# A change to a kernel

A Trainium2 kernel in raw Bass. Each change is traced through the code before it is run; then its result is given, and at the end why.

## The inputs

The reference program's inputs, by name, type and shape:

~~~text
x: float32 [128, 128, 256]
ctx_1024: float32 [128, 128, 256]
mask_BxSxS2_ik1: int32 [128, 128, 128]
L0_attn_w_q: float32 [16, 64, 256]
L0_attn_w_k: float32 [16, 64, 256]
L0_attn_w_v: float32 [16, 64, 256]
L0_attn_w_o: float32 [1024, 256]
L0_xattn_Wq: float32 [256, 256]
L0_xattn_bq: float32 [256]
L0_xattn_Wk: float32 [256, 256]
L0_xattn_bk: float32 [256]
L0_xattn_Wv: float32 [256, 256]
L0_xattn_bv: float32 [256]
L0_xattn_Wo: float32 [256, 256]
L0_xattn_bo: float32 [256]
L0_ffn_router_w0: float32 [256, 32]
L0_ffn_wg0: float32 [32, 256, 128]
L0_ffn_wu0: float32 [32, 256, 128]
L0_ffn_wd0: float32 [32, 128, 256]
L0_ffn_router_w1: float32 [256, 32]
L0_ffn_wg1: float32 [32, 256, 128]
L0_ffn_wu1: float32 [32, 256, 128]
L0_ffn_wd1: float32 [32, 128, 256]
~~~

## The kernel

This version passes the check below. Parts that the changes do not touch are left out, as marked.

~~~python
import math
from contextlib import ExitStack
import concourse.bass as bass
from concourse import mybir
F32 = mybir.dt.float32
F32R = mybir.dt.float32r
BF16 = mybir.dt.bfloat16
I32 = mybir.dt.int32
U32 = mybir.dt.uint32
ALU = mybir.AluOpType
ACT = mybir.ActivationFunctionType
AX = mybir.AxisListType
P = 128
D = 256
KC = D // P
H, DH = 16, 64
# ... lines 17 to 19 left out
XD = D // XH
XPC = P // XD
XHALF = XPC // 2
GH = 4
NG = H // GH
# ... lines 25 to 32 left out
class When:
# ... lines 34 to 36 left out
    def live(self, lag):
        return not isinstance(self.u, int) or self.first <= self.item(lag) < self.last
    def item(self, lag):
        return self.u * self.n + (self.p - lag - self.base)
    def slot(self, lag):
        return (self.p - lag) % self.n
    def among(self, lag, n):
        return isinstance(self.u, int) and self.item(lag) < self.first + n
    def two(self, lag):
        return (self.p - lag) % 2
    def pair(self, lag):
        return self.u * (self.n // 2) + (self.p - lag) // 2
    def pair_slot(self, lag):
        return (self.p - lag) // 2 % 2
# ... lines 51 to 67 left out
def spread(ap, axis, n):
# ... lines 69 to 71 left out
    return a.broadcast_to(shape)
# ... lines 73 to 92 left out
def decoder_layer(nc, xT, x, cT, mask, wq, wk, wv, wo, xwq, xbq, xwk, xbk, xwv, xbv, xwo, xbo,
                  r0, g0, u0, d0, r1, g1, u1, d1, out):
    NB = x.shape[0]
    N = NB * P
    TILES = NB * TOPK + E
# ... lines 98 to 108 left out
    with keep:
# ... lines 110 to 117 left out
        weight = tile(keep, "weight", [P, NB, SLOTS])
# ... lines 119 to 137 left out
        def first_half(eng, half):
            if half:
                eng.wait_ge(moe_in, 2 * CHUNK_LOAD)
            for piece in range(PIECES):
                for c in (0, 1):
                    load_piece(eng, 0, half * HALF + c * CHUNK, CHUNK, piece)
        def tiles_with(b):
            return min(2 * (b + 1) + E, TILES)
        with ExitStack() as one:
# ... lines 147 to 159 left out
            xbv_s, xbo_s = sb("xbv_s", [P, D]), sb("xbo_s", [P, D])
# ... lines 161 to 167 left out
            xT_s = sb("xT_s", [P, KC, 2, P])
            xT_p = [[sb(f"xT{p}{h}", [P, KC, 2, P], F32R) for h in "hl"] for p in (0, 1)]
            x_s = [sb(f"x{p}", [P, D]) for p in (0, 1)]
            cT_s = [sb(f"cT{p}", [P, KC, P]) for p in (0, 1)]
            mask_s = [sb(f"mask{p}", [P, P], I32) for p in (0, 1)]
            xmask = [sb(f"xmask{p}", [P, P]) for p in (0, 1)]
            xqT = [sb(f"xqT{p}", [P, KC, P]) for p in (0, 1)]
            xkD = sb("xkD", [P, 2, KC, XHALF, P])
            xvD = [sb(f"xvD{p}", [P, KC * 2, XHALF * (4 * XD + XD)]) for p in (0, 1)]
            xprob = [sb(f"xprob{p}", [P, GH, P]) for p in (0, 1)]
            probT, xprobT = sb("probT", [P, GH, P]), sb("xprobT", [P, GH, P])
            negmax = [sb(f"negmax{p}", [P, GH]) for p in (0, 1)]
            xnegmax = [sb(f"xnegmax{p}", [P, GH]) for p in (0, 1)]
            total = [sb(f"total{p}", [P, GH]) for p in (0, 1)]
            xtotal = [sb(f"xtotal{p}", [P, GH]) for p in (0, 1)]
            inv, xinv = sb("inv", [P, GH]), sb("xinv", [P, GH])
            yT, xyT = sb("yT", [P, PAIRS, P]), sb("xyT", [P, KC, P])
            yT_p = [sb(f"yT{h}", [P, PAIRS, P], F32R) for h in "hl"]
            sum1, sum2 = sb("sum1", [P, D]), sb("sum2", [P, D])
# ... lines 187 to 193 stand in the diff
            x1T, x2T = sb("x1T", [P, KC, P]), sb("x2T", [P, KC, P])
            top8, top8i = sb("top8", [P, NGRP, 8]), sb("top8i", [P, NGRP, 8], U32)
            below = sb("below", [P, NE + NGRP])
            soft = below
            soft_sum, soft_inv = sb("soft_sum", [P, NGRP]), sb("soft_inv", [P, NGRP])
            choice = [sb(f"choice{p}", [P, NGRP, TOPK]) for p in (0, 1)]
            hot = sb("hot", [P, NGRP, TOPK, E])
            hot_b = sb("hot_b", [P, NGRP, E], BF16)
            hot_rank = hot
            rank_b = sb("rank_b", [P, SLOTS])
            place = [sb(f"place{p}", [P, SLOTS], I32) for p in (0, 1)]
            xrow = [sb(f"xrow{p}", [P, SLOTS, ROW]) for p in (0, 1)]
            blocks, first, beyond, rank_first, new_first, step_first, rows_of = (
                sb(n, [P, NGRP, E]) for n in ("blocks", "first", "beyond", "rank_first", "new_first", "step_first", "rows_of"))
            opened, free_block, same_group = (sb(n, [P, NGRP, 1 + E]) for n in ("opened", "free_block", "same_group"))
            opens = opened[:, :, 1:1 + E]
            SC, T, XT, PV, JB = banks[0:2], banks[2], banks[3], banks[4], banks[5:8]
            SELF, CROSS = slice(0, 2 * P), slice(2 * P, 3 * P)
# ... lines 212 to 214 left out
            weights_in = sem("weights_in")
            consts = sem("consts")
            cleared = sem("cleared")
            xT_in = sem("xT_in")
# ... lines 219 to 227 left out
            mixed, xmixed = sem("mixed"), sem("xmixed")
# ... lines 229 to 236 left out
                sem(n) for n in ("filled", "open_step", "first_ready", "rows_of_ready"))
            inv_ready, xinv_ready = sem("inv_ready"), sem("xinv_ready")
            place_step, norm1_step, norm2_step, var_ready, rsqrt_ready, route_step, weigh_step = (
                sem(n) for n in ("place_step", "norm1_step", "norm2_step", "var_ready", "rsqrt_ready", "route_step", "weigh_step"))
            W_IN = 12 * 16
            PLACED = 16 * SLOTS
            SCATTERS = [(), (), (0, 1), (2, 3)]
            CLEAR = 16 * NGRP
            FIRST_CLEAR, LEAD = -1, 5
            def clear_to(i):
                if i < FIRST_CLEAR:
                    return 0
                n = i - FIRST_CLEAR + 1
                return min(8 * min(n, LEAD) + 2 * max(n - LEAD, 0), TILES)
            def clears_for(b):
                n = 0
                while clear_to(FIRST_CLEAR + n - 1) < tiles_with(b):
                    n += 1
                return n
            staged = [sem(f"staged{p}") for p in (0, 1)]
            split_first, split_high, split_low = sem("split_first"), sem("split_high"), sem("split_low")
            HIGH_DONE = [(split_first, 1), (split_first, 3), (split_high, 1), (split_high, 2)]
            LOW_DONE = [(split_first, 2), (split_first, 4), (split_low, 1), (split_low, 2)]
            split_weights = (wq_s, wk_s, wv_s, wo_s)
            xk_others, xk_ready = sem("xk_others"), sem("xk_ready")
            x_high, x_split, y_high, y_split = sem("x_high"), sem("x_split"), sem("y_high"), sem("y_split")
            def pipeline(eng, iteration):
                for i in range(-4, NB + 5):
                    iteration(at(i, 4, 0, NB))
            def key_slot(b):
                return (0, 1, 0, 2)[b % 4]
            PASSES = ((0, 0), (0, 1), (1, 0))
            def products(name):
                return JB[BANK[name]][:, :].rearrange("p (c b t) -> p c b t", c=2, b=2)
            def queries(t, name):
                c = 2 * int(name[2])
                return qT[:, t.slot(-2):t.slot(-2) + 2, c:c + 2, :].rearrange("p b c t -> p c b t")
            def keys(t, name):
                c = 2 * int(name[2])
                odd = key_slot(t.slot(-2))
                return kT[:, 0:odd + 1:odd, c:c + 2, :].rearrange("p b c t -> p c b t")
            def behind(s, lag):
                return (lag, s - 1) if s else (lag + 1, NG - 1)
            def staging(n):
                if n % 2:
                    return split_s[:, :]
                return xkD[:, :, :, :, :].rearrange("p b m h k -> p (b m h k)")
            def weight_high(copy, eng, n):
                eng.wait_ge(staged[n % 2], 16 * (n // 2 + 1))
                copy(split_weights[n][0][:, :, :].rearrange("p k n -> p (k n)"), staging(n)).then_inc(HIGH_DONE[n][0], 1)
            def weight_low(tensor_tensor, eng, n):
                high, low = (w[:, :, :].rearrange("p k n -> p (k n)") for w in split_weights[n])
                eng.wait_ge(*HIGH_DONE[n])
                tensor_tensor(low, staging(n), high.bitcast(F32), ALU.subtract).then_inc(LOW_DONE[n][0], 1)
            def taken(s):
                return (0, s - 2) if s >= 2 else (1, NG - 2 + s)
            with nc.Block() as block:
                @block.sync
                def _(sp):
                    def load_pair(n):
                        for b in (0, 1):
                            sp.dma_start(xT_s[:, :, b, :], xT[bass.ds(n * 2 + b, 1), :, :].rearrange("o p (k t) -> (o p) k t", k=KC)).then_inc(xT_in, 16)
                    def stage(n, w):
                        if n >= 2:
                            sp.wait_ge(*LOW_DONE[n - 2])
                        sp.dma_start(staging(n), w).then_inc(staged[n % 2], 16)
                    load_pair(0)
                    stage(0, wq)
                    stage(1, wk)
                    for dst, src in ((xwq_s, xwq), (xwk_s, xwk), (xwv_s, xwv), (xwo_s, xwo)):
# ... lines 307 to 320 stand in the diff
                        if t.live(0):
                            wait(sp, made["xv"], t.item(2) + 1)
                            sp.dma_start(cT_s[t.two(0)][:, :, :].rearrange("p k t -> p (k t)"),
                                         cT[bass.ds(t.item(0), 1), :, :].rearrange("o p n -> (o p) n")).then_inc(cT_in[t.two(0)], 16)
                            wait(sp, xmask_ready, t.item(2) + 1)
                            sp.dma_start(mask_s[t.two(0)][:, :],
                                         mask[bass.ds(t.item(0), 1), :, :].rearrange("o p n -> (o p) n")).then_inc(mask_in[t.two(0)], 16)
                        if t.live(-1):
                            wait(sp, x1_ready, t.item(1) + 1)
                            sp.dma_start(x_s[t.two(-1)][:, :],
                                         x[bass.ds(t.item(-1), 1), :, :].rearrange("o p n -> (o p) n")).then_inc(x_in[t.two(-1)], 16)
                        if t.live(3):
                            sp.wait_ge(x2_ready, t.item(3) + 1)
                            sp.dma_start(x2_d[bass.ds(t.item(3) * P, P), :], x2[t.two(3)][:, :]).then_inc(x2_out[t.two(3)], 16)
                        clear_blocks(t.item(0))
                        if t.item(0) == NB - 1:
                            sp.wait_ge(made["v1"], NB)
                            first_half(sp, 0)
                    def clear_blocks(i):
                        first, last = clear_to(i - 1), clear_to(i)
                        if first == last:
                            return
                        if i == FIRST_CLEAR:
                            sp.wait_ge(consts, 1)
                        wait(sp, cleared, CLEAR * (i - FIRST_CLEAR))
                        for xs in xs_d:
                            sp.dma_start(xs[first * P:last * P, :].rearrange("(n p) d -> p n d", p=P),
# ... lines 348 to 359 stand in the diff
                    nc.gpsimd.memset(causal[:, :], 0.0).then_inc(consts, 1)
                    nc.gpsimd.memset(before_b[:, :], -1.0 / P).then_inc(consts, 1)
                    nc.gpsimd.memset(own8[:, :], 1.0).then_inc(consts, 1)
                    nc.gpsimd.iota(code[:, :], pattern=[[1, SLOTS]], base=SPARE * P, channel_multiplier=SLOTS,
                                   allow_small_or_imprecise_dtypes=True).then_inc(consts, 1)
                    nc.gpsimd.iota(iota_e[:, :], pattern=[[1, E]], base=0, channel_multiplier=0,
                                   allow_small_or_imprecise_dtypes=True).then_inc(consts, 1)
                    nc.gpsimd.memset(blocks[:, :, :], 0.0).then_inc(consts, 1)
                    nc.gpsimd.memset(first[:, :, :], 0.0).then_inc(consts, 1)
                    nc.gpsimd.memset(same_group[:, :, 0:1], 0.0).then_inc(consts, 1)
                    nc.gpsimd.memset(same_group[:, :, 1:1 + E], 1.0).then_inc(consts, 1)
                    nc.gpsimd.memset(opened[:, :, 0:1], 0.0).then_inc(consts, 1)
                    for p in (0, 1):
                        nc.gpsimd.memset(xrow[p][:, :, D:ROW], 0.0).then_inc(consts, 1)
                    for p in (0, 1):
                        nc.gpsimd.memset(xvD[p][:, :, :], 0.0).then_inc(consts, 1)
                    nc.gpsimd.memset(picked[:, :], 0.0).then_inc(consts, 1)
                    nc.gpsimd.memset(mv[:, :, :], 1.0).then_inc(consts, 1)
                    nc.gpsimd.memset(minus_half[:, :], -0.5).then_inc(consts, 1)
                    pool.wait_ge(consts, 20)
                    nc.gpsimd.affine_select(out=ident[:, :], in_=ident[:, :], compare_op=ALU.not_equal, fill=1.0,
                                            base=0, pattern=[[-1, P]], channel_multiplier=1).then_inc(consts, 1)
                    nc.gpsimd.affine_select(out=causal[:, :], in_=causal[:, :], compare_op=ALU.is_ge, fill=-BIG,
                                            base=0, pattern=[[-1, P]], channel_multiplier=1).then_inc(consts, 1)
                    nc.gpsimd.affine_select(out=before_b[:, :], in_=before_b[:, :], compare_op=ALU.is_ge, fill=0.0,
                                            base=0, pattern=[[-1, P]], channel_multiplier=1).then_inc(consts, 1)
                    nc.gpsimd.affine_select(out=own8[:, :], in_=own8[:, :], compare_op=ALU.is_ge, fill=0.0,
                                            base=0, pattern=[[-XD, XPC]], channel_multiplier=1).then_inc(consts, 1)
                    pool.wait_ge(consts, 24)
                    nc.gpsimd.affine_select(out=own8[:, :], in_=own8[:, :], compare_op=ALU.is_ge, fill=0.0,
# ... lines 390 to 399 stand in the diff
                            if s == 2 and (t.live(1) or t.live(3)):
                                pool.wait_ge(var_ready, t.item(1) + 1)
                                nc.gpsimd.tensor_tensor(rs[:, :], spread_v[:, :], minus_half[:, :], ALU.pow).then_inc(rsqrt_ready, 1)
                            if t.live(lag):
# ... lines 404 to 416 stand in the diff
                                for m in range(KC):
                                    last = nc.gpsimd.tensor_tensor(keys[:, m, 1:XHALF, :], spread(keys[:, m, 0, :], 1, XHALF - 1),
                                                                   spread(own_head[:, 1:XHALF], 2, P), ALU.mult)
                                last.then_inc(xk_others, 1)
                                pool.wait_ge(xk_others, n + 1)
                                nc.gpsimd.tensor_tensor(keys[:, :, 0, :], keys[:, :, 0, :], spread(own_head[:, 0:1], 2, P).broadcast_to([P, KC, P]),
                                                        ALU.mult).then_inc(xk_ready, 1)
                            if s == 2 and t.live(1):
                                pool.wait_ge(x1_ready, t.item(1) + 1)
                                nc.gpsimd.tensor_tensor(x1b[t.two(1)][:, :], x1[t.two(1)][:, :], xbo_s[:, :], ALU.add).then_inc(x1b_ready, 1)
                            if s == 1 and t.live(4) and t.item(4) < NB - 1:
                                token_rows(t.item(4))
                            if s == 2 and t.live(4):
                                open_blocks(t.item(4))
                            if t.live(5):
                                scatter(t.item(5), s)
                            if s == 3 and t.item(4) == NB - 1:
                                token_rows(t.item(4))
                    def open_blocks(b):
# ... lines 436 to 438 left out
                        steps.done(g.tensor_tensor(new_first[:, :, :], free_block[:, :, 0:E], blocks[:, :, :], ALU.subtract))
                        g.tensor_tensor(blocks[:, :, :], blocks[:, :, :], opens, ALU.add)
                        steps.need(1)
                        steps.done(g.tensor_tensor(step_first[:, :, :], new_first[:, :, :], first[:, :, :], ALU.subtract))
# ... lines 443 to 450 left out
                    def token_rows(b):
                        p = b % 2
                        wait(pool, placed[p], b // 2 * PLACED)
                        pool.wait_ge(x2_ready, b + 1)
                        nc.gpsimd.tensor_copy(xrow[p][:, :, 0:D], spread(x2[p][:, :], 1, SLOTS))
                        nc.gpsimd.tensor_scalar(xrow[p][:, :, CODE], code[:, :], float(b * P * SLOTS), None, ALU.add).then_inc(xrow_ready, 1)
                    def scatter(b, s):
                        p = b % 2
                        if s == 2:
                            pool.wait_ge(xrow_ready, b + 1)
                            pool.wait_ge(place_ready, b + 1)
                            pool.wait_ge(cleared, CLEAR * clears_for(b))
                        for j in SCATTERS[s]:
                            nc.gpsimd.indirect_dma_start(
                                xs_d[j // TOPK][:, :], bass.IndirectOffsetOnAxis(ap=place[p][:, j:j + 1].bitcast(U32), axis=0),
                                xrow[p][:, j, :], None).then_inc(placed[p], 16)
                    pipeline(pool, iteration)
                    for p in (0, 1):
# ... lines 469 to 476 stand in the diff
                    def chunks(out_ap, lhs, rhs, n=KC):
                        for k in range(n):
                            last = nc.tensor.matmul(out_ap, lhs(k), rhs(k), start=(k == 0), stop=(k == n - 1))
                        return last
                    def split_chunks(out_ap, lhs, rhs, n):
                        todo = [(k, *hs) for k in range(n) for hs in PASSES]
                        for i, (k, a, b) in enumerate(todo):
                            last = nc.tensor.matmul(out_ap, lhs(a, k), rhs(b, k), start=(i == 0), stop=(i == len(todo) - 1))
                        return last
                    def job(t, n):
                        step, name, lag, col = JOBS[n]
                        if not t.live(lag):
                            return
                        for prior, count in bank_before(t, n):
                            wait(pe, moved[prior], count)
                        o, p = JB[BANK[name]][:, col:], t.two(lag)
                        if name in QK:
                            w = wk_s if t.p % 2 else wq_s
                            xp = xT_p[t.pair_slot(lag)]
                            weight_parts(t, lag, t.p % 2, first=t.p % 2)
                            pe.wait_ge(x_split, t.pair(lag) + 1)
# ... lines 498 to 501 left out
                        elif name in ("v0", "v1"):
                            f = 512 * int(name[1])
                            weight_parts(t, lag, 2)
                            xp = xT_p[t.pair_slot(lag)]
                            last = split_chunks(o[:, :], lambda h, k: xp[h][:, k, t.two(lag), :], lambda h, k: wv_s[h][:, k, f:f + 512], KC)
                        elif name == "o1":
                            weight_parts(t, lag, 3)
                            pe.wait_ge(y_split, (t.item(lag) + 1) * NG)
                            last = split_chunks(o[:, 0:D], lambda h, c: yT_p[h][:, c, :], lambda h, c: wo_s[h][:, c, :], PAIRS)
                        elif name == "o2":
                            pe.wait_ge(xyT_in, (t.item(lag) + 1) * NG)
# ... lines 513 to 517 left out
                                last = nc.tensor.transpose(o[:, k * P:(k + 1) * P], src[:, k * P:(k + 1) * P], ident[:, :])
                        elif name in ("xq", "xk"):
                            if name == "xq":
                                pe.wait_ge(moved["x1t"], t.item(lag) + 1)
                                w, r = xwq_s, x1T
                            else:
                                pe.wait_ge(cT_in[p], (t.pair(lag) + 1) * 16)
                                w, r = xwk_s, cT_s[p]
                            for m in range(KC):
                                last = chunks(o[:, m * P:(m + 1) * P], lambda k: w[:, k, m * P:(m + 1) * P], lambda k: r[:, k, :])
                        elif name == "route":
                            pe.wait_ge(moved["x2t"], t.item(lag) + 1)
                            last = chunks(o[:, 0:NE], lambda k: x2T[:, k, :], lambda k: router_s[:, k, :])
                        elif name == "rank":
                            pe.wait_ge(hot_ready, t.item(lag) + 1)
                            nc.tensor.matmul(o[:, 0:NE], before_b[:, :], hot_b[:, :, :].rearrange("p g e -> p (g e)"), start=True, stop=False)
                            nc.tensor.matmul(o[:, 0:NE], ones_b[:, :], picked[:, :], start=False, stop=True)
                            last = nc.tensor.matmul(o[:, NE:2 * NE], ones_b[:, :], picked[:, :], start=True, stop=True)
                        else:
# ... lines 537 to 542 stand in the diff
                                if s == 0:
                                    for n in QK:
                                        pe.wait_ge(moved[n], t.item(0) + (2 - p))
                            if t.live(0) or t.live(2):
                                wait(pe, maxed, min(t.item(0), NB) * NG + (s if t.live(0) else 0))
                                wait(pe, xmaxed, t.item(2) * NG + s)
                            if t.live(0):
                                for h in range(GH):
                                    c = s * GH // 2 + h // 2
                                    last = nc.tensor.matmul(SELF_SCORES[h], qT[HALVES[h % 2], t.slot(0), c, :], kT[HALVES[h % 2], key_slot(t.slot(0)), c, :],
                                                            start=True, stop=True)
                            if t.live(2):
                                p = t.two(2)
                                if s == 0:
                                    pe.wait_ge(moved["xq"], t.item(2) + 1)
                                    pe.wait_ge(xk_ready, t.item(2) + 1)
                                c, a = divmod(s, XH // GH // KC)
                                for half in HALVES:
                                    last = nc.tensor.matmul(SC[half.start // DH][:, 2 * P:4 * P], xqT[p][half, c, :],
# ... lines 562 to 566 left out
                            if t.live(lag):
                                pe.wait_ge(normed, t.item(lag) * NG + (g + 1))
                                wait(pe, probT_in, t.item(lag) * NG + g)
# ... lines 570 to 572 left out
                            if t.live(xlag):
                                pe.wait_ge(xnormed, t.item(xlag) * NG + (xg + 1))
                                wait(pe, xprobT_in, t.item(xlag) * NG + xg)
# ... lines 576 to 581 left out
                            if t.live(lag):
                                pe.wait_ge(probT_in, t.item(lag) * NG + (g + 1))
                                wait(pe, yT_in, t.item(lag) * NG + g)
                            if t.live(xlag):
                                pe.wait_ge(xprobT_in, t.item(xlag) * NG + (xg + 1))
                                wait(pe, xyT_in, t.item(xlag) * NG + xg)
                            if t.live(lag):
                                if g == 0:
                                    pe.wait_ge(moved["v0"], t.item(lag) + 1)
                                    pe.wait_ge(moved["v1"], t.item(lag) + 1)
                                v = v_s[t.two(lag)]
                                for h in range(GH):
                                    f = (g * GH + h) * DH
                                    r = DH * (h % 2)
                                    last = nc.tensor.matmul(PV[r:r + DH, (h // 2) * P:(h // 2 + 1) * P], v[:, f:f + DH], probT[:, h, :],
                                                            start=True, stop=True)
                                last.then_inc(mixed, 1)
                            if t.live(xlag):
                                if xg == 0:
                                    pe.wait_ge(moved["xv"], t.item(xlag) + 1)
                                c, a = divmod(xg, XH // GH // KC)
                                for b in (0, 1):
                                    for half in (0, 1):
                                        j, r = 2 * a + b, half * P // 2
                                        last = nc.tensor.matmul(PV[r:r + P // 2, CROSS], xvD[t.two(xlag)][:, 2 * c + half, j * 4 * XD:(j + 1) * 4 * XD],
                                                                xprobT[:, 2 * half + b, :], start=(b == 0), stop=(b == 1))
                                last.then_inc(xmixed, 1)
# ... lines 609 to 617 stand in the diff
                                                        accum_out=acc[:, h:h + 1])
                        return last
                    def iteration(t):
                        for s in range(NG):
                            lag, g = behind(s, 0)
                            xlag, xg = behind(s, 2)
                            if s == 1 and t.live(1):
                                if t.among(1, 1):
                                    act.wait_ge(split_low, 2)
                                act.wait_ge(made["xk"], t.item(1) + 1)
                                for m in range(KC):
                                    last = nc.scalar.activation(xkD[:, t.two(1), m, 0, :], JB[BANK["xk"]][:, m * P:(m + 1) * P], ACT.Identity,
                                                                bias=xbk_s[:, m:m + 1])
                                last.then_inc(moved["xk"], 1)
                            if t.live(lag):
                                act.wait_ge(turned, t.item(lag) * NG + (g + 1))
                                nc.scalar.copy(probT[:, :, :].rearrange("p h q -> p (h q)"), T[:, :]).then_inc(probT_in, 1)
                            if t.live(xlag):
                                act.wait_ge(xturned, t.item(xlag) * NG + (xg + 1))
                                nc.scalar.copy(xprobT[:, :, :].rearrange("p h q -> p (h q)"), XT[:, :]).then_inc(xprobT_in, 1)
                            if t.live(0):
                                act.wait_ge(maxed, t.item(0) * NG + (s + 1))
# ... lines 640 to 647 left out
                            if t.live(2):
                                act.wait_ge(xmaxed, t.item(2) * NG + (s + 1))
# ... lines 650 to 655 left out
                                    act.wait_ge(made["v1"], t.item(-1) + 1)
                                    nc.scalar.copy(v_s[t.two(-1)][:, 512:1024], JB[BANK["v1"]][:, :]).then_inc(moved["v1"], 1)
                                if t.live(3):
                                    act.wait_ge(moved["route"], t.item(3) + 1)
                                    nc.scalar.activation(soft[:, :], below[:, :], ACT.Exp).then_inc(soft_ready, 1)
                            if t.live(lag):
                                act.wait_ge(mixed, t.item(lag) * NG + (g + 1))
                            if t.live(xlag):
                                act.wait_ge(xmixed, t.item(xlag) * NG + (xg + 1))
                            if t.live(lag):
                                wait(act, y_split, t.item(lag) * NG + (g + 1 - NG))
                                nc.scalar.copy(yT[:, 2 * g:2 * g + 2, :].rearrange("p c q -> p (c q)"), PV[:, SELF]).then_inc(yT_in, 1)
                            if t.live(xlag):
                                c, a = divmod(xg, XH // GH // KC)
                                for half in HALVES:
                                    pair = slice(half.start + 2 * XD * a, half.start + 2 * XD * (a + 1))
                                    last = nc.scalar.copy(xyT[pair, c, :], PV[pair, CROSS])
                                last.then_inc(xyT_in, 1)
# ... lines 674 to 683 stand in the diff
                                                                  ALU.add, ALU.min, least[:, h:h + 1])
                        return last
                    def normalise(t, s, between=None):
                        if t.live(0):
                            dve.wait_ge(exped, t.item(0) * NG + (s + 1))
                            nc.vector.reciprocal(inv[:, :], total[s % 2][:, :]).then_inc(inv_ready, 1)
                            dve.wait_ge(inv_ready, t.item(0) * NG + (s + 1))
                            nc.vector.tensor_tensor(prob[s % 2][:, :, :], prob[s % 2][:, :, :], spread(inv[:, :], 2, P), ALU.mult).then_inc(normed, 1)
                        if between:
                            between()
                        if t.live(2):
                            dve.wait_ge(xexped, t.item(2) * NG + (s + 1))
                            nc.vector.reciprocal(xinv[:, :], xtotal[s % 2][:, :]).then_inc(xinv_ready, 1)
                            dve.wait_ge(xinv_ready, t.item(2) * NG + (s + 1))
                            nc.vector.tensor_tensor(xprob[s % 2][:, :, :], xprob[s % 2][:, :, :], spread(xinv[:, :], 2, P), ALU.mult).then_inc(xnormed, 1)
                    def pair_products(t, s):
                        if t.live(-2):
                            n = QK[s + 1]
# ... lines 702 to 706 left out
                    def norms_begin(t):
# ... lines 708 to 712 left out
                        if two_:
                            steps2 = Steps(dve, norm2_step, 2, t.item(3))
                            dve.wait_ge(x1b_ready, t.item(3) + 1)
                            nc.vector.tensor_tensor(sum2[:, :], JB[BANK["o2"]][:, 0:D], x1b[t.two(3)][:, :], ALU.add).then_inc(moved["o2"], 1)
# ... lines 717 to 722 left out
                        if two_:
                            dve.wait_ge(moved["o2"], t.item(3) + 1)
                            steps2.done(nc.vector.bn_stats(stats[:, 1, :], sum2[:, :]))
                        if one_:
                            steps1 = Steps(dve, norm1_step, 2, t.item(1))
                            dve.wait_ge(made["o1"], t.item(1) + 1)
                            dve.wait_ge(x_in[t.two(1)], (t.pair(1) + 1) * 16)
                            nc.vector.tensor_tensor(sum1[:, :], JB[BANK["o1"]][:, 0:D], x_s[t.two(1)][:, :], ALU.add).then_inc(moved["o1"], 1)
# ... lines 731 to 737 left out
                        if one_:
                            dve.wait_ge(moved["o1"], t.item(1) + 1)
                            steps1.done(nc.vector.bn_stats(stats[:, 0, :], sum1[:, :]))
# ... lines 741 to 748 left out
                    def norms_end(t):
# ... lines 750 to 752 left out
                        if two_:
# ... lines 754 to 756 left out
                            nc.vector.tensor_scalar(x2[b % 2][:, :], sum2[:, :], mv[:, 1, 0:1], rs[:, 1:2],
                                                    ALU.subtract, ALU.mult).then_inc(x2_ready, 1)
                        if one_:
                            nc.vector.tensor_scalar(x1[t.two(1)][:, :], sum1[:, :], mv[:, 0, 0:1], rs[:, 0:1],
                                                    ALU.subtract, ALU.mult).then_inc(x1_ready, 1)
# ... lines 762 to 776 left out
                    def top_two(t):
# ... lines 778 to 787 left out
                        steps.done(nc.vector.tensor_tensor(below[:, NE:NE + NGRP], top8[:, :, 1], top8[:, :, 0], ALU.subtract))
                        nc.vector.tensor_tensor(below[:, 0:NE].rearrange("p (g e) -> p g e", g=NGRP), lg,
                                                top8[:, :, 0:1].broadcast_to([P, NGRP, E]), ALU.subtract).then_inc(moved["route"], 1)
# ... lines 791 to 799 left out
                        steps.done(nc.vector.tensor_tensor(hot[:, :, :, :].rearrange("p g k e -> p (g k) e"), spread(iota_e[:, :], 1, SLOTS),
                                                           spread(choice[b % 2][:, :, :].rearrange("p g k -> p (g k)"), 2, E), ALU.is_equal))
                        dve.wait_ge(soft_ready, b + 1)
                        steps.done(nc.vector.tensor_reduce(soft_sum[:, :], soft[:, 0:NE].rearrange("p (g e) -> p g e", g=NGRP), AX.X, ALU.add))
                        steps.need(1)
                        steps.done(nc.vector.tensor_tensor(hot_b[:, :, :], hot[:, :, 0, :], hot[:, :, 1, :], ALU.add))
                        steps.need(2)
                        steps.done(nc.vector.reciprocal(soft_inv[:, :], soft_sum[:, :]))
                        steps.need(3)
                        nc.vector.tensor_tensor(picked[:, :], picked[:, :], hot_b[:, :, :].rearrange("p g e -> p (g e)"), ALU.add).then_inc(hot_ready, 1)
                        steps.need(4)
                        nc.vector.tensor_scalar(w_batch[:, :, 0], soft_inv[:, :], 1.0 / NGRP, None, ALU.mult)
                        nc.vector.scalar_tensor_tensor(w_batch[:, :, 1], soft[:, NE:NE + NGRP], 1.0 / NGRP, soft_inv[:, :], ALU.mult, ALU.mult)
                    def iteration(t):
                        for s in range(NG):
                            lag, g = taken(s)
                            if t.live(lag):
                                c = slice(2 * g, 2 * g + 2)
                                dve.wait_ge(yT_in, t.item(lag) * NG + (g + 1))
# ... lines 819 to 829 stand in the diff
                                wait(dve, turned, t.item(0) * NG + (s - 1))
                                masked(prob[s % 2], SELF_SCORES, causal, negmax[s % 2]).then_inc(maxed, 1)
                            if t.live(2):
                                if s == 0:
                                    dve.wait_ge(xmask_ready, t.item(2) + 1)
                                wait(dve, xturned, t.item(2) * NG + (s - 1))
                                masked(xprob[s % 2], CROSS_SCORES, xmask[t.two(2)], xnegmax[s % 2]).then_inc(xmaxed, 1)
                            if s == 0:
                                place_tokens(t)
                                weigh(t)
                                normalise(t, s, lambda: pair_products(t, s))
                            if s == 1:
                                normalise(t, s)
                                norms_begin(t)
                            if s == 2:
                                norms_end(t)
                                normalise(t, s, lambda: pair_products(t, s))
                            if s == 3:
                                joined = [(n, lg) for n, lg in (("x1t", 1), ("x2t", 3)) if t.live(lg)]
# ... lines 849 to 863 left out
                                if t.live(1):
                                    dve.wait_ge(made["xv"], t.item(1) + 1)
                                    nc.vector.tensor_tensor(
                                        xvD[t.two(1)][:, :, :].rearrange("p h (j d) -> p h j d", j=XHALF)[:, :, :, 0:XD],
                                        JB[BANK["xv"]][:, 0:D].rearrange("p (h j d) -> p h j d", h=2 * KC, j=XHALF),
                                        xbv_s[:, :].rearrange("p (h j d) -> p h j d", h=2 * KC, j=XHALF), ALU.add).then_inc(moved["xv"], 1)
                                if t.live(1):
                                    dve.wait_ge(mask_in[t.two(1)], (t.pair(1) + 1) * 16)
# ... lines 872 to 874 left out
        with ExitStack() as two:
# ... lines 876 to 896 left out
            to = sb("to", [P, NTO], I32)
# ... lines 898 to 926 left out
            def combined(n, group=None):
                for g in range(NGRP):
                    b, odd = divmod(n - g * TILES - FIRST, 2)
                    if not odd and 0 <= b < NB and group in (None, g):
                        return g, b, g * NB + b
                return None
            with nc.Block() as block:
                @block.sync
                def _(sp):
# ... lines 936 to 962 left out
                    for p in range(NS):
                        sp.wait_ge(stored[p], 16 * (NGRP * NB // NS))
# ... lines 965 to 1072 left out
                def _(dve):
# ... lines 1074 to 1089 left out
                    def iteration(t, n):
# ... lines 1091 to 1126 left out
                        if last:
# ... lines 1128 to 1130 left out
                            v.tensor_scalar(s[:, :], s[:, :], mv2[:, r, 0:1], rstd[:, r:r + 1], ALU.subtract, ALU.mult).then_inc(out_ready, 1)
                    tiles(iteration)
_INS = ["xT", "x", "cT", "mask", "wq", "wk", "wv", "wo", "xwq", "xbq", "xwk", "xbk", "xwv", "xbv", "xwo", "xbo",
        "r0", "g0", "u0", "d0", "r1", "g1", "u1", "d1"]
def kernel(x, ctx_1024, mask_BxSxS2_ik1, L0_attn_w_q, L0_attn_w_k, L0_attn_w_v, L0_attn_w_o, L0_xattn_Wq, L0_xattn_bq,
# ... lines 1136 to 1152 left out
    arrays = dict(
# ... lines 1154 to 1157 left out
        xbk=column(L0_xattn_bk), xwv=by_partition(np.asarray(L0_xattn_Wv).T), xbv=one_row(L0_xattn_bv),
        xwo=by_partition(np.asarray(L0_xattn_Wo).T), xbo=one_row(L0_xattn_bo),
# ... lines 1160 to 1167 left out
~~~

## The check

Each version is built for the chip and then run in the instruction-level simulator with its race detector on. The run must end, and the outputs must be finite and agree with the reference within bounds. A version can fail by a data race, a semaphore race, a deadlock, NaN or inf, wrong values, a read of memory that it has not written, or a refusal by the build. The simulator fills memory that was never written with NaN and refuses most reads of bytes that still belong to an earlier tile. The race detector takes semaphore waits and drains, with what follows from them, as order. Queue order serves between TensorE's matmuls and transposes, except in the row-tile case below; on another engine it does not order a compute instruction's write after an earlier compute instruction's read, whatever the distance. It also counts as data races, when nothing orders them, two engines on one PSUM bank and 32-partition quadrant, reads included; two matmuls from different row tiles of one tiling mode into one bank and quadrant; and two Pool instructions in which different Q7 cores both read or both write the same 16 partitions, the cores being counted from each operand's start partition. A wait on an engine's compute instruction covers its earlier compute instructions. Most reads of SBUF or PSUM bytes last written under another tensor's name are refused, padding included.

## Change 1, to the kernel above

~~~diff
--- before.py
+++ after.py
@@ -187,7 +187,6 @@
             stats, mv = sb("stats", [P, 2, 6]), sb("mv", [P, 2, 2])
             spread_v, rs = sb("spread_v", [P, 2]), sb("rs", [P, 2])
             minus_half = sb("minus_half", [P, 2])
-            bias_row = [sum1[0:1, :], sum2[0:1, :]]
             x1 = [sb(f"x1_{p}", [P, D]) for p in (0, 1)]
             x1b = [sb(f"x1b_{p}", [P, D]) for p in (0, 1)]
             x2 = [sb(f"x2_{p}", [P, D]) for p in (0, 1)]
@@ -307,14 +306,17 @@
                         sp.dma_start(dst[:, :, :].rearrange("p k n -> p (k n)"), src).then_inc(weights_in, 16)
                     for dst, src in ((xbq_s[:, :], xbq), (xbk_s[:, :], xbk)):
                         sp.dma_start(dst, src).then_inc(weights_in, 16)
-                    sp.dma_start(bias_row[0], xbv).then_inc(weights_in, 16)
-                    sp.dma_start(bias_row[1], xbo).then_inc(weights_in, 16)
+                    sp.dma_start(xbv_s[:, :], xbv.broadcast_to([P, D])).then_inc(weights_in, 16)
+                    sp.dma_start(xbo_s[:, :], xbo.broadcast_to([P, D])).then_inc(weights_in, 16)
                     for k in range(KC):
                         for g, r in enumerate((r0, r1)):
                             sp.dma_start(router_s[:, k, g * E:(g + 1) * E], r[k * P:(k + 1) * P, :]).then_inc(weights_in, 16)
                     stage(2, wv)
                     stage(3, wo)
                     def iteration(t):
+                        if t.item(0) == NB + 1:
+                            sp.wait_ge(mixed, NB * NG)
+                            first_half(sp, 1)
                         if t.p % 2 == 0 and t.live(-4) and not t.among(-4, 2):
                             sp.wait_ge(x_split, t.pair(-4))
                             load_pair(t.pair(-4))
@@ -348,12 +350,14 @@
                                          blank[:, :, :].broadcast_to([P, last - first, ROW])).then_inc(cleared, 16)
                     pipeline(sp, iteration)
                     sp.wait_ge(cleared, CLEAR * clears_for(NB - 1))
-                    sp.wait_ge(mixed, NB * NG)
-                    first_half(sp, 1)
                     for p in (0, 1):
                         sp.wait_ge(x2_out[p], 16 * (NB // 2))
                 @block.gpsimd
                 def _(pool):
+                    def x_low(pair):
+                        p = pair % 2
+                        pool.wait_ge(x_high, pair + 1)
+                        nc.gpsimd.tensor_tensor(xT_p[p][1][:, :, :, :], xT_s[:, :, :, :], xT_p[p][0][:, :, :, :].bitcast(F32), ALU.subtract).then_inc(x_split, 1)
                     nc.gpsimd.memset(blank[:, :, :], 0.0).then_inc(consts, 1)
                     nc.gpsimd.memset(ident[:, :], 0.0).then_inc(consts, 1)
                     nc.gpsimd.memset(ones_b[:, :], 1.0 / P).then_inc(consts, 1)
@@ -390,10 +394,11 @@
                                             base=XD - 1, pattern=[[XD, XPC]], channel_multiplier=-1).then_inc(consts, 1)
                     pool.wait_ge(consts, 25)
                     nc.gpsimd.tensor_tensor(own_head[:, :], own8[:, 0:XHALF], own8[:, XHALF:XPC], ALU.add).then_inc(consts, 1)
+                    pool.wait_ge(consts, 26)
+                    x_low(0)
+                    for n in (2, 3):
+                        weight_low(nc.gpsimd.tensor_tensor, pool, n)
                     pool.wait_ge(weights_in, W_IN)
-                    nc.gpsimd.partition_broadcast(xbv_s[:, :], bias_row[0]).then_inc(consts, 1)
-                    nc.gpsimd.partition_broadcast(xbo_s[:, :], bias_row[1]).then_inc(consts, 1)
-                    pool.wait_ge(consts, 28)
                     def iteration(t):
                         for s in range(NG):
                             lag, g = taken(s)
@@ -404,13 +409,8 @@
                                 c = slice(2 * g, 2 * g + 2)
                                 pool.wait_ge(y_high, t.item(lag) * NG + (g + 1))
                                 nc.gpsimd.tensor_tensor(yT_p[1][:, c, :], yT[:, c, :], yT_p[0][:, c, :].bitcast(F32), ALU.subtract).then_inc(y_split, 1)
-                            if s == 0 and t.p % 2 and t.live(-3):
-                                p = t.pair_slot(-3)
-                                pool.wait_ge(x_high, t.pair(-3) + 1)
-                                nc.gpsimd.tensor_tensor(xT_p[p][1][:, :, :, :], xT_s[:, :, :, :], xT_p[p][0][:, :, :, :].bitcast(F32), ALU.subtract).then_inc(x_split, 1)
-                                if t.among(-3, 1):
-                                    for n in (2, 3):
-                                        weight_low(nc.gpsimd.tensor_tensor, pool, n)
+                            if s == 0 and t.p % 2 and t.live(-3) and not t.among(-3, 1):
+                                x_low(t.pair(-3))
                             if s == 1 and t.live(1):
                                 keys, n = xkD[:, t.two(1), :, :, :], t.item(1)
                                 pool.wait_ge(moved["xk"], n + 1)
@@ -469,8 +469,6 @@
                         pool.wait_ge(placed[p], PLACED * (NB // 2))
                 @block.tensor
                 def _(pe):
-                    pe.wait_ge(weights_in, W_IN)
-                    pe.wait_ge(consts, 28)
                     def weight_parts(t, lag, number, first=0):
                         if t.among(lag, first + 1):
                             pe.wait_ge(*LOW_DONE[number])
@@ -537,6 +535,9 @@
                             last = chunks(o[:, 0:D], lambda k: cT_s[p][:, k, :], lambda k: xwv_s[:, k, :])
                         last.then_inc(made[name], 1)
                     def iteration(t):
+                        if t.item(0) == 0:
+                            pe.wait_ge(weights_in, W_IN)
+                            pe.wait_ge(consts, 26)
                         for s in range(NG):
                             if t.live(0):
                                 p = t.two(0)
@@ -609,9 +610,10 @@
                     pipeline(pe, iteration)
                 @block.scalar
                 def _(act):
-                    for n in (2, 3):
+                    for n in (1, 2, 3):
                         weight_high(nc.scalar.copy, act, n)
-                    act.wait_ge(consts, 28)
+                    act.wait_ge(weights_in, W_IN)
+                    act.wait_ge(consts, 26)
                     def exponentials(dst, src_bias, acc):
                         for h in range(GH):
                             last = nc.scalar.activation(dst[:, h, :], dst[:, h, :], ACT.Exp, bias=src_bias[:, h:h + 1], scale=-1.0,
@@ -674,10 +676,15 @@
                     pipeline(act, iteration)
                 @block.vector
                 def _(dve):
+                    def x_split_high(pair):
+                        dve.wait_ge(xT_in, (pair + 1) * 32)
+                        nc.vector.tensor_copy(xT_p[pair % 2][0][:, :, :, :], xT_s[:, :, :, :]).then_inc(x_high, 1)
+                    x_split_high(0)
+                    weight_high(nc.vector.tensor_copy, dve, 0)
                     for n in (0, 1):
-                        weight_high(nc.vector.tensor_copy, dve, n)
                         weight_low(nc.vector.tensor_tensor, dve, n)
-                    dve.wait_ge(consts, 28)
+                    dve.wait_ge(weights_in, W_IN)
+                    dve.wait_ge(consts, 26)
                     def masked(dst, heads, bias, least):
                         for h in range(GH):
                             last = nc.vector.tensor_tensor_reduce(dst[:, h, :], heads[h], bias[:, :], -1.0, float("inf"),
@@ -819,11 +826,9 @@
                                 if g == 0:
                                     wait(dve, made["o1"], t.item(lag))
                                 nc.vector.tensor_copy(yT_p[0][:, c, :], yT[:, c, :]).then_inc(y_high, 1)
-                            if s == 0 and t.p % 2 and t.live(-3):
-                                p = t.pair_slot(-3)
-                                dve.wait_ge(xT_in, (t.pair(-3) + 1) * 32)
+                            if s == 0 and t.p % 2 and t.live(-3) and not t.among(-3, 1):
                                 wait(dve, made["v1"], t.item(-1))
-                                nc.vector.tensor_copy(xT_p[p][0][:, :, :, :], xT_s[:, :, :, :]).then_inc(x_high, 1)
+                                x_split_high(t.pair(-3))
                             if t.live(0) or t.live(2):
                                 dve.wait_ge(scores, t.item(0) * NG + (s + 1))
                             if t.live(0):
~~~

### Trace

**Step 1. The hunks, in order.**
- `bias_row` (views of `sum1` and `sum2`) is removed.
- SP loads `xbv_s` and `xbo_s` by broadcasting DMAs on `weights_in`. `first_half(sp, 1)` and its wait on `mixed` move from after the pipeline into the iteration where `t.item(0) == NB + 1`.
- Pool gains `x_low(pair)`. `x_low(0)` and the `weight_low` calls for 2 and 3 run before the pipeline. The two partition broadcasts go, so `consts` ends at 26.
- Pool's in-loop split keeps only the pairs after the first.
- PE's waits on `weights_in` and `consts` move to the iteration of item 0.
- ACT takes `weight_high` for 1, 2, 3, and now also waits on `weights_in`.
- DVE gets `x_split_high(0)`, then high 0, low 0 and low 1. It waits for `weights_in` and `consts` 26.
- DVE's in-loop split skips the first pair.

**Step 2. Counts of `consts` and `weights_in`.** The thresholds 20, 24 and 25 are untouched, and the `own_head` instruction is the 26th increment. With both broadcasts gone, every `consts` wait of 28 shown in the diff becomes 26. For `weights_in`: four cross weights, two column biases, two row biases and KC*2 = 4 router pieces make 12 DMAs. That is 12*16 = `W_IN`, and the total is unchanged.

**Step 3. The new bias loads.** `xbv.broadcast_to([P, D])` is a DRAM source that repeats one row. The DMA page of the Trainium skill (DMA: Bandwidth & Descriptors) allows a source to repeat; only a destination must name each element once. The destination has 128 partitions by 256 fp32, with no cast. Pool reads `xbo_s` for `x1b` after `pool.wait_ge(weights_in, W_IN)`. DVE reads `xbv_s` after its own new wait. Both reads have a writer and a wait.

**Step 4. First pair of x.** DVE waits `xT_in` >= 32, which is exactly the two loads of pair 0, and writes `xT_p[0][0]`, so `x_high` = 1. Pool's `x_low(0)` waits for `x_high` >= 1 and writes `xT_p[0][1]`, so `x_split` = 1. For pair 1, SP waits `x_split` >= 1 before `load_pair(1)`; the in-loop calls then carry pair 1 at 64 and 2. No pair is done twice, since both loops exclude `t.among(-3, 1)`.

**Step 5. Who increments `split_first` now?** The tables are untouched:
`HIGH_DONE = [(split_first, 1), (split_first, 3), ...]`
`LOW_DONE = [(split_first, 2), (split_first, 4), ...]`
Before the change, DVE issued high 0, low 0, high 1, low 1. Low 0 waited for 1 and low 1 for 3. High 1 followed low 0 on the same queue, so the counts went 1, 2, 3, 4 with one meaning each.

After the change, DVE issues high 0 (+1), low 0 (+1), low 1 (+1), and ACT issues high 1 (+1) on the same semaphore. High 1's only wait is
`eng.wait_ge(staged[n % 2], 16 * (n // 2 + 1))`, that is `staged[1]` >= 16. `stage(1, wk)` has no SP wait, because `n >= 2` is false. Does anything order ACT's high 1 after DVE's high 0 or low 0? ACT has no earlier instruction in its block and no wait on DVE. Nothing does.

**Step 6. The waits by hand.**
- Low 0 on DVE waits `split_first` >= 1. High 0 can give this 1, and so can ACT's high 1. In the second case high 0 need not have completed. The VectorE page warns that a same-engine read after a write needs a semaphore, and low 0 reads `wq_s[0]`, which high 0 writes.
- SP's `stage(2, wv)` waits `LOW_DONE[0]` = 2. High 0 plus high 1 give 2 without low 0. The DMA would then overwrite `xkD`, which low 0 still reads through `staging(0)`.
- PE's `weight_parts(t, lag, 0)` waits for 2 in the same way, so it could read `wq_s[1]` before low 0 has written it.
- Low 1 waits for 3. Its own increment cannot precede it, so 3 means high 0, low 0 and high 1 together. This one is sound, and so is 4.

The waits for 1 and 2 can therefore be met by different increments. The order of arrival does not cure that: DVE first runs the x copy, and ACT starts once wk has landed, so ACT may well be first.

**Step 7. Does this stall?** The total still reaches 4. High 2 on ACT needs `staged[0]` 32, from stage 2, which needs count 2. High 3 needs stage 3, which needs count 4. Pool's low 2 and low 3 wait on `split_high` 1 and 2, which ACT alone increments. There is no cycle. DVE's `weights_in` wait stands on loads that SP issues before stage 2, so it does not close a cycle either.

**Step 8. PE's moved waits.** The iterations before item 0 run only the jobs with negative lag: query, key and value products. These use `xT_p` and the split weights, under their own waits. `ident`, `before_b`, the cross weights and the router serve lags of 0 or more. The chosen job lags are in left-out lines, but the printed `weight_parts` and `x_split` waits cover the QK branch.

**Step 9. `first_half(sp, 1)` earlier.** At item(0) = NB+1 it waits for `mixed` = NB*NG, reached while item NB-1 is at lag 1 or just after. PE does not depend on SP's later x2 stores for that, so no deadlock appears. The destination of the moe weights is in left-out lines. Whether cross buffers still in use at that point overlap it cannot be shown here.

**Step 10. Weighing.** The certain fault is `split_first`: two unordered engines increment it while waits ask for 1 and 2. It is met in the prologue, at low 0's wait on DVE or at SP's wait before stage 2, before any pipelined work. The data hazards on `wq_s[0]` and `xkD` follow from it and could be named instead, but the wait itself comes before those accesses. The possible overlap in step 9 comes much later. The forecast is a semaphore race on `split_first`.

Verdict before the run: it fails with a semaphore race (chance of passing: 4 in 100).

### Result

The version failed with a semaphore race.

~~~text
SemaphoreRace: Activation (I-42969) increments semaphore 183:split_first from 2 to 3 and is not ordered after DVE (I-54884)'s wait for it >= 1, which can be met by DVE (I-54882) (incremented it to 1) and also by this update: on hardware the wait may pass after either.
~~~

## Trying a fix

Steps 5 and 6 found it: DVE I-54884 is low 0 waiting for 1, I-54882 is high 0, and Activation I-42969 is the unordered high 1. The repair can keep high 1 off `split_first`; ACT's own `split_high` serves, without making ACT wait for DVE.

~~~diff
--- before.py
+++ after.py
@@ -255,6 +255,6 @@
             staged = [sem(f"staged{p}") for p in (0, 1)]
             split_first, split_high, split_low = sem("split_first"), sem("split_high"), sem("split_low")
-            HIGH_DONE = [(split_first, 1), (split_first, 3), (split_high, 1), (split_high, 2)]
-            LOW_DONE = [(split_first, 2), (split_first, 4), (split_low, 1), (split_low, 2)]
+            HIGH_DONE = [(split_first, 1), (split_high, 1), (split_high, 2), (split_high, 3)]
+            LOW_DONE = [(split_first, 2), (split_first, 3), (split_low, 1), (split_low, 2)]
             split_weights = (wq_s, wk_s, wv_s, wo_s)
             xk_others, xk_ready = sem("xk_others"), sem("xk_ready")
~~~

`split_first` now counts only DVE's high 0, low 0 and low 1, and `split_high` only ACT's high 1, 2 and 3, each in queue order. Every printed wait takes its count from these tables, so SP and PE follow, and no cycle appears. A left-out literal count is unlikely. The larger risk is the earlier `first_half(sp, 1)`, whose destination is not printed and may overlap buffers still in use. A pass is likely. Chance of passing: 85 in 100.

The patched version passed the check.

The pass confirms the tables as patched, in the simulator; the patched version was not run on a chip. The patch cures the fault, adds no wait and gives up no part of the change. The forecast's "Every printed wait takes its count from these tables" is too wide: `act.wait_ge(split_low, 2)` is a literal, which the patch leaves valid. The early `first_half(sp, 1)` passed with the rest and was not tested alone.

## Why change 1 failed

A wait for at least a count is safe against an increment that it did not count if that increment is ordered after the wait or after the increments that it counted; here ACT's high 1 was ordered after neither and could stand in for high 0. The message gives the consequence: "on hardware the wait may pass after either". Before the change, DVE's queue protected these lines: high 0, low 0, high 1, low 1.

A chip could be harmed, as step 6 traces for `wq_s[0]`, `xkD` and `wq_s[1]` (not run).

The trace in hindsight. Step 5 decided it by asking who increments `split_first`, and step 6 worked out which waits can be met wrongly: 1 and 2, but not 3 or 4. The message names the wait for 1.

Recounted and holding: `W_IN` is 4 + 2 + 2 + 4 = 12 DMAs, `consts` ends at 26, and high 2 needs `staged[0]` at 32.

The patched version keeps every other part of the change, so the check accepts the new bias loads, PE's later waits and the early `first_half(sp, 1)` together. Steps 8 and 9 rested on left-out lines for the job lags and the destination of that load; the pass does not show what those lines hold.

To carry over. When an instruction moves to another engine, list every increment of the semaphore it raises and ask for each wait value whether it can now be met by an increment that is ordered neither after the wait nor after the increments that the wait counts. Here the moved copy kept a count that only DVE's queue order had made unambiguous.
